# Doubling the edge batch from four tiles to eight, with one-hot storage, PSUM banks, pools and pipeline depths laid out again to fit

A Trainium2 kernel in Tile, reviewed for correctness before it was run.

## The reference

~~~python
import numpy as np
import jax
import jax.numpy as jnp
def _softmax(x, axis=-1):
    return jax.nn.softmax(x, axis=axis)
def _gelu(x):
    return jax.nn.gelu(x, approximate=True)
def _silu(x):
    return jax.nn.silu(x)
def _sigmoid(x):
    return jax.nn.sigmoid(x)
def _layernorm(x, axis=-1, eps=1e-05):
    m = jnp.mean(x, axis=axis, keepdims=True)
    v = jnp.var(x, axis=axis, keepdims=True)
    return (x - m) / jnp.sqrt(v + eps)
def _scatter_add(tgt, idx, src, axis=0):
    return tgt.at[idx].add(src)
def _segment_sum(src, seg, n):
    return jax.ops.segment_sum(src, seg, n)
kernel_name = 'mk_gnn_resnorm_d1_gnn_r8_db2771'
def setup_inputs(seed: int=0):
    np.random.seed(seed)
    _w = jnp.asarray
    def _rec_inputs():
        import jax
        import jax.numpy as jnp
        _gk = jax.random.key(seed)
        x = -0.000202 + 1 * jax.random.normal(jax.random.fold_in(_gk, 1), (6250, 128), jnp.float32)
        _s = jax.random.randint(jax.random.fold_in(_gk, 2), (100000,), 0, 6250, jnp.int32)
        _d = jax.random.randint(jax.random.fold_in(_gk, 3), (100000,), 0, 6250, jnp.int32)
        _loop = jnp.arange(6250, dtype=jnp.int32)
        src = jnp.concatenate([_s, _d, _loop])
        dst = jnp.concatenate([_d, _s, _loop])
        _o = jnp.argsort(dst, stable=True)
        src = src[_o]
        dst = dst[_o]
        edge_attr_128 = -6.47781e-05 + 0.999943 * jax.random.normal(jax.random.fold_in(_gk, 11), (206250, 128), jnp.float32)
        return (x, src, dst, edge_attr_128)
    x, src, dst, edge_attr_128 = _rec_inputs()
    def _L0_gnn_setup():
        import jax, jax.numpy as jnp
        import numpy as np
        N_NODES = 6250
        N_EDGES = 200000
        DIM_H = 128
        N_HEADS = 8
        OUT_DIM = DIM_H // N_HEADS
        key = jax.random.key(seed)
        ks = jax.random.split(key, 7)
        scale = 1.0 / np.sqrt(DIM_H)
        return {'h': jax.random.normal(ks[0], (N_NODES, DIM_H), dtype=jnp.float32), 'edge_attr': jax.random.normal(ks[1], (N_EDGES, DIM_H), dtype=jnp.float32), 'WQ': jax.random.normal(ks[2], (DIM_H, DIM_H), dtype=jnp.float32) * scale, 'WK': jax.random.normal(ks[3], (DIM_H, DIM_H), dtype=jnp.float32) * scale, 'WV': jax.random.normal(ks[4], (DIM_H, DIM_H), dtype=jnp.float32) * scale, 'WE': jax.random.normal(ks[5], (DIM_H, DIM_H), dtype=jnp.float32) * scale, 'edge_index': jax.random.randint(ks[6], (2, N_EDGES), 0, N_NODES, dtype=jnp.int64)}
    _L0_gnn_all = _L0_gnn_setup()
    _L0_gnn_in = {k: v for k, v in _L0_gnn_all.items() if k in ('WQ', 'WK', 'WV', 'WE')}
    del _L0_gnn_all
    return {'x': x, 'src': src, 'dst': dst, 'edge_attr_128': edge_attr_128, 'L0_gnn_WQ': _L0_gnn_in['WQ'], 'L0_gnn_WK': _L0_gnn_in['WK'], 'L0_gnn_WV': _L0_gnn_in['WV'], 'L0_gnn_WE': _L0_gnn_in['WE']}
def reference(x, src, dst, edge_attr_128, L0_gnn_WQ, L0_gnn_WK, L0_gnn_WV, L0_gnn_WE):
    import jax
    import jax.numpy as jnp
    def _L0_gnn_ref(h, edge_attr, WQ, WK, WV, WE, edge_index):
        import jax, jax.numpy as jnp
        import numpy as np
        N_NODES = 6250
        N_EDGES = 200000
        DIM_H = 128
        N_HEADS = 8
        OUT_DIM = DIM_H // N_HEADS
        N = h.shape[0]
        H, D = (N_HEADS, OUT_DIM)
        Qh = (h @ WQ).reshape(N, H, D)
        Kh = (h @ WK).reshape(N, H, D)
        Vh = (h @ WV).reshape(N, H, D)
        Eh = (edge_attr @ WE).reshape(-1, H, D)
        src, dst = (edge_index[0], edge_index[1])
        inv_sqrt_d = 1.0 / np.sqrt(D).astype(np.float32)
        score = jnp.einsum('ehd,ehd,ehd->eh', Kh[src], Qh[dst], Eh) * inv_sqrt_d
        score = jnp.exp(jnp.clip(score, -5.0, 5.0))
        msg = Vh[src] * score[:, :, None]
        wV = jax.ops.segment_sum(msg, dst, num_segments=N)
        Z = jax.ops.segment_sum(score, dst, num_segments=N)
        h_out = wV / (Z[:, :, None] + 1e-06)
        return h_out.reshape(N, H * D)
    edge_index = jnp.stack([src, dst])
    x = _layernorm(x + _L0_gnn_ref(x, edge_attr_128, L0_gnn_WQ, L0_gnn_WK, L0_gnn_WV, L0_gnn_WE, edge_index), axis=-1)
    return x
_drawn_inputs = setup_inputs
def setup_inputs(seed=0):
    import zlib
    import numpy as np
    out = dict(_drawn_inputs(seed))
    spreads = {}
    factors = {}
    for name, (base, spread) in spreads.items():
        noise = np.random.default_rng([zlib.crc32(name.encode()), seed]).standard_normal(out[name].shape)
        drawn = base * np.exp(spread * noise) if base else spread * noise
        out[name] = jnp.asarray(drawn.astype(out[name].dtype))
    for name, factor in factors.items():
        out[name] = (out[name] * factor).astype(out[name].dtype)
    return out
~~~

## The kernel before

This version passed the check below.

~~~python
from contextlib import ExitStack
import concourse.bass as bass
import concourse.tile as tile
from concourse import mybir
from concourse.bass import ds
from concourse._compat import with_exitstack
F32 = mybir.dt.float32
I32 = mybir.dt.int32
BF16 = mybir.dt.bfloat16
U8 = mybir.dt.uint8
AF = mybir.ActivationFunctionType
ALU = mybir.AluOpType
AX = mybir.AxisListType
P = 128
N, E, D, H, DH = 6250, 206250, 128, 8, 16
NT = (E + P - 1) // P
EPAD = NT * P
B = 4
G = 4
HW = 64
HALF = 16
DRIFT = 24
LEFT, RIGHT = 43, 128
XC = LEFT + N + RIGHT
MW = D + H
CH = 8
GB = 14
XB = 12
LOCK = XB + 6
STEP = 3
GLEAD = 2
OHB = (3, 5)
TAIL = 8
LAST = NT - TAIL
QL = N // P
HEAD = 132
NG = (NT + G - 1) // G
AHEAD = 2
EB = 6
SLAG = 2
WT = 8
RC = 16
NJ = (NT + WT - 1) // WT
QW = 42
QP = 3
QROWS = QP * QW
QLOOK = 3
QREG = 16
COL0 = 32
COLP = (13, 5)
COLA = (8, 13)
COLV = (8, 3)
COLL = 8
RING = 4096
SUMS = 8
XT_AT = RING + P
NB = (N + P - 1) // P
def cut_batches():
    out, t = [], 0
    while t < NT:
        k = B
        if t >= NT - TAIL:
            k = 2 if NT - t > 3 else 1
        out.append(range(t, t + k))
        t += k
    return out
def column_tiles():
    batches = cut_batches()
    at = (COL0 + k * COLP[0] // COLP[1] for k in range(len(batches)))
    return [batches[b][-1] for b in at if b < len(batches) and batches[b][-1] < NT - TAIL - 4 * B]
def pair_of(t):
    return (t // (2 * G), t // G % 2) if t < LAST else (NT, 1)
def pair_start(k):
    return (2 * k * G * N + NT // 2) // NT - DRIFT
def window_start(t):
    k, half = pair_of(t)
    return QL * P + HW if k == NT else pair_start(k) + HALF * half
def q_built(j):
    return min(NB, (j * N // NJ + 3 * P - 1) // P)
@with_exitstack
def edge_attention(ctx: ExitStack, tc: tile.TileContext, x, xT, srcT, srcC, dstT, dstB, dst0, bnd, lo, eaT,
                   wq, wkv, we, out, kv, qtab, qs, relD):
    nc = tc.nc
    cp = ctx.enter_context(tc.tile_pool(name="const", bufs=1))
    xT_sb = cp.tile([P, XC], F32, name="xT_sb")
    C0 = min(NT, HEAD)
    src_sb = [cp.tile([P, C0], I32, name="src0"), cp.tile([P, max(1, NT - C0)], I32, name="src1")]
    nc.sync.dma_start(src_sb[0], srcT[:, :C0])
    wkv_sb = cp.tile([D, 2 * D], F32, name="wkv_sb")
    nc.scalar.dma_start(wkv_sb, wkv)
    NX = 6
    cuts = [XC * i // NX for i in range(NX + 1)]
    for a, b in zip(cuts, cuts[1:]):
        nc.sync.dma_start(xT_sb[:, a:b], xT[:, a:b])
    wq_sb = cp.tile([D, D], F32, name="wq_sb")
    we_sb = cp.tile([D, D], F32, name="we_sb")
    nc.scalar.dma_start(we_sb, we)
    nc.scalar.dma_start(wq_sb, wq)
    dst_sb = cp.tile([P, NT], I32, name="dst_sb")
    rel = dst_sb.bitcast(F32)
    ones = cp.tile([P, 1], F32, name="ones")
    nc.vector.memset(ones, 1.0)
    iota_f = cp.tile([P, P], F32, name="iota_f")
    shift = cp.tile([P, 3 * P], F32, name="shift")
    ident = cp.tile([P, P], F32, name="ident")
    halves = [[cp.tile([P, B, P], F32, name=f"onehot{h}{i}") for i in range(OHB[h])] for h in range(2)]
    cnt_i = cp.tile([1, 1], I32, name="cnt_i")
    batches = cut_batches()
    nbat = len(batches)
    col_batches = [t // B for t in column_tiles()]
    col_half = (len(col_batches) + 1) // 2
    col_at = cp.tile([col_half, 2, P], I32, name="col_at")
    def src_col(t):
        return src_sb[0][:, t:t + 1] if t < C0 else src_sb[1][:, t - C0:t - C0 + 1]
    with ExitStack() as fast:
        ip = fast.enter_context(tc.tile_pool(name="init", bufs=1))
        nc.scalar.dma_start(dst_sb[:, :C0], dstT[:, :C0])
        lo_sb = ip.tile([P, NG], I32, name="lo_sb")
        nc.scalar.dma_start(lo_sb, lo)
        io_i = ip.tile([P, 3 * P], I32, name="io_i")
        nc.gpsimd.iota(io_i, pattern=[[1, 3 * P]], base=-P, channel_multiplier=-1)
        io2 = ip.tile([P, P], I32, name="io2")
        nc.gpsimd.iota(io2, pattern=[[1, P]], base=0, channel_multiplier=0)
        nc.vector.tensor_scalar(shift[:HW], io_i[:HW], 0, None, op0=ALU.is_equal)
        nc.vector.tensor_scalar(shift[HW:], io_i[HW:], HALF - HW, None, op0=ALU.is_equal)
        nc.vector.tensor_scalar(ident, io_i[:, P:2 * P], 0, None, op0=ALU.is_equal)
        for h in range(2):
            for tl in halves[h]:
                nc.vector.memset(tl[:, :, HW - HW * h:P - HW * h], 0.0)
        nc.vector.tensor_copy(iota_f, io2)
        dB_sb = [ip.tile([P, WT * P], I32, name="dB_sb", bufs=1)]
        nc.scalar.dma_start(dB_sb[0][:min(P, NJ)], dstB[:min(P, NJ)])
        bnd_c = ip.tile([P, (NJ + P - 1) // P], I32, name="bnd_c")
        nc.scalar.dma_start(bnd_c, bnd[1:].rearrange("o (g p) -> p (o g)", p=P))
        starts = ip.tile([1, NJ], I32, name="starts")
        nc.scalar.dma_start(starts, dst0)
        bnd_r = ip.tile([1, NJ], I32, name="bnd_r")
        nc.scalar.dma_start(bnd_r, bnd[:1, :NJ])
        nc.vector.tensor_tensor(starts, starts, bnd_r, op=ALU.min)
        nc.vector.tensor_scalar(starts, starts, QP, None, op0=ALU.mult)
        third = ip.tile([P, 1], I32, name="third")
        nc.gpsimd.iota(third, pattern=[[0, 1]], base=0, channel_multiplier=21846)
        nc.vector.tensor_scalar(third, third, 16, None, op0=ALU.arith_shift_right)
        node = ip.tile([P, 1], F32, name="node")
        nc.vector.tensor_copy(node, third)
        cn = ip.tile([P, 16], F32, name="cn")
        nc.vector.memset(cn, 0.0)
        counts = []
        def count(rows, cl, vals, hi):
            nc.vector.tensor_scalar(cl, vals, 0.0, float(hi), op0=ALU.max, op1=ALU.min)
            nc.vector.tensor_tensor(cl, cl, vals, op=ALU.is_equal)
            nc.vector.tensor_reduce(cn[:rows, len(counts):len(counts) + 1], cl, axis=AX.X, op=ALU.add)
            counts.append(rows)
        def from_window(i):
            a, k = i * P, min(P, NJ - i * P)
            if i == len(dB_sb):
                dB_sb.append(ip.tile([P, WT * P], I32, name="dB_sb", bufs=1))
                nc.sync.dma_start(dB_sb[i][:k], dstB[a:a + k])
            d = dB_sb[i]
            w = ip.tile([P, 1], F32, name="wq0", bufs=2)
            nc.vector.tensor_tensor(w[:k], d[:k, :1], bnd_c[:k, i:i + 1], op=ALU.min)
            r = ip.tile([P, WT * P], BF16, name="relq", bufs=1)
            nc.vector.tensor_scalar(r[:k], d[:k], w[:k], None, op0=ALU.subtract)
            nc.sync.dma_start(relD[a:a + k], r[:k])
            cl = wp.tile([P, WT * P], F32, name="clq", tag="kvst", bufs=2)
            count(k, cl[:k], r[:k], QW - 1)
        def relative(a, b):
            while a < b:
                g = a // G
                if a % G or b - a < G:
                    e = min(b, (g + 1) * G)
                    nc.vector.tensor_tensor(rel[:, a:e], dst_sb[:, a:e],
                                            lo_sb[:, g:g + 1].to_broadcast([P, e - a]), op=ALU.subtract)
                else:
                    e = b - (b - a) % G
                    k = (e - a) // G
                    nc.vector.tensor_tensor(
                        rel[:, a:e].rearrange("p (g t) -> p g t", t=G),
                        dst_sb[:, a:e].rearrange("p (g t) -> p g t", t=G),
                        lo_sb[:, g:g + k, None].to_broadcast([P, k, G]), op=ALU.subtract)
                a = e
        relative(0, C0)
        def late_loads():
            if NT > C0:
                nc.sync.dma_start(src_sb[1], srcT[:, C0:])
                nc.sync.dma_start(dst_sb[:, C0:], dstT[:, C0:])
        def count_inside():
            W = 4 * 2 * D
            for a in range(0, NT, W):
                e = min(NT, a + W)
                cl = wp.tile([P, W], F32, name="cl", tag="kvst", bufs=2)[:, :e - a]
                count(P, cl, rel[:, a:e], HW - 1)
            nc.vector.tensor_reduce(cn[:, :1], cn, axis=AX.X, op=ALU.add)
            pc = psT.tile([1, 1], F32, name="pc", tag="oT")
            nc.tensor.matmul(pc, cn[:, :1], ones, start=True, stop=True)
            nc.vector.tensor_copy(cnt_i, pc)
        gp = fast.enter_context(tc.tile_pool(name="gather", bufs=GB))
        ep = fast.enter_context(tc.tile_pool(name="edges", bufs=EB))
        wp = fast.enter_context(tc.tile_pool(name="work", bufs=3))
        sp = fast.enter_context(tc.tile_pool(name="sums", bufs=7))
        psE = fast.enter_context(tc.tile_pool(name="psE", bufs=1, space=bass.MemoryType.PSUM))
        psQ = fast.enter_context(tc.tile_pool(name="psQ", bufs=1, space=bass.MemoryType.PSUM))
        psT = fast.enter_context(tc.tile_pool(name="psT", bufs=2, space=bass.MemoryType.PSUM))
        psA = fast.enter_context(tc.tile_pool(name="psA", bufs=2, space=bass.MemoryType.PSUM))
        psX = fast.enter_context(tc.tile_pool(name="psX", bufs=1, space=bass.MemoryType.PSUM))
        iota_p = psX.tile([P, HW], F32, name="iota_p")
        exp_p = psX.tile([P, B, H], F32, name="exp_p")
        nc.vector.tensor_copy(iota_p, iota_f[:, :HW])
        def pair_bank(i, name, shape):
            pool, tag = ((psE, "eps"), (psT, "oT"), (psQ, "qps"), (psT, "oT"))[i % 4]
            return pool.tile(shape, F32, name=name, tag=tag)
        KB = 4
        def table(b0):
            st = wp.tile([P, KB, 2 * D], F32, name="kvst", bufs=2)
            blocks = range(b0, min(NB, b0 + KB))
            for b in blocks:
                n = min(P, N - b * P)
                ps = pair_bank(b, "kvacc", [P, 2 * D])
                made = nc.tensor.matmul(ps[:n], xT_sb[:, LEFT + b * P:LEFT + b * P + n], wkv_sb,
                                        start=True, stop=True)
                if b % 2:
                    nc.vector.tensor_copy(st[:n, b - b0, :], ps[:n])
                else:
                    nc.scalar.copy(st[:n, b - b0, :], ps[:n])
            full = [b for b in blocks if (b + 1) * P <= N]
            if full:
                nc.sync.dma_start(
                    kv[b0 * P:(b0 + len(full)) * P].rearrange("(b p) f -> p b f", p=P),
                    st[:, :len(full), :])
            if len(full) < len(blocks):
                b = blocks[-1]
                nc.sync.dma_start(kv[b * P:N], st[:N - b * P, b - b0, :])
            return made
        manual = []
        xbs, stores, norms, pending, waiting, ready, finished, loaded_x = {}, [], [], [], [], [], [], set()
        built, qwork, loaded, regs, rels = [], [], {}, [], {}
        def q_rows(q):
            n = min(P, N - q * P)
            ps = psT.tile([P, D], F32, name="qrows", tag="oT")
            nc.tensor.matmul(ps[:n], xT_sb[:, LEFT + q * P:LEFT + q * P + n], wq_sb, start=True, stop=True)
            yield ps
            st = wp.tile([P, QP, D], BF16, name="qst", bufs=2)
            r1 = wp.tile([P, D], F32, name="qr1", bufs=2)
            yield nc.vector.tensor_copy(st[:n, 0, :], ps[:n])
            yield nc.vector.tensor_tensor(r1[:n], ps[:n], st[:n, 0, :], op=ALU.subtract)
            yield nc.vector.tensor_copy(st[:n, 1, :], r1[:n])
            yield nc.vector.tensor_tensor(st[:n, 2, :], r1[:n], st[:n, 1, :], op=ALU.subtract)
            nc.sync.dma_start(qs[q * P * QP:(q * P + n) * QP].rearrange("(p s) f -> p s f", s=QP), st[:n])
            built.append(q)
        def build_q(until, now):
            while qwork or (now and len(built) < until):
                if not qwork:
                    qwork.append(q_rows(len(built)))
                if next(qwork[0], None) is None:
                    qwork.pop()
                if not now:
                    break
        def load_q(j):
            if j >= NJ or j in loaded:
                return
            if j % QREG == 0:
                regs[:] = nc.values_load_multi_w_load_instructions(
                    starts[0:1, j:min(NJ, j + QREG)], engines=(mybir.EngineType.SP,),
                    min_val=0, max_val=(N - QW) * QP,
                    skip_runtime_bounds_check_because="starts are bounded by bnd")[1]
            loaded[j] = wp.tile([QROWS, D], BF16, name="qw", bufs=QLOOK + 2)
            nc.sync.dma_start(loaded[j], qs[ds(regs[j % QREG], QROWS), :])
        def load_rel(c):
            if c in rels or c * RC >= NT:
                return
            n = min(RC, NT - c * RC) * P
            rels[c] = wp.tile([QROWS, RC * P], BF16, name="relb", bufs=2)
            nc.sync.dma_start(rels[c][:, :n], relD.rearrange("j e -> (j e)")[None, c * RC * P:c * RC * P + n]
                              .to_broadcast([QROWS, n]))
        chunks, aggs, sums, st8, expanded = {}, {}, {}, {}, {}
        def load_chunk(c):
            if c in chunks or c * CH >= NT:
                return
            n = min(CH, NT - c * CH) * P
            tl = ep.tile([P, CH * P], F32, name="ea")
            nc.sync.dma_start(tl[:, :n], eaT[:, c * CH * P:c * CH * P + n])
            chunks[c] = tl
        def ea_tiles(t, n):
            load_chunk(t // CH)
            j = t % CH * P
            return chunks[t // CH][:, j:j + n * P]
        def lag(b):
            return max(STEP, 12 - (b - LOCK) // 40)
        col_tiles, xT_bytes = {}, xT_sb.bitcast(U8)
        used = [0, 0]
        copied, projected = {}, []
        def columns(eng, b, share=1.0):
            size, runs = COLA if eng is nc.scalar else COLV
            first = 0 if eng is nc.scalar else COLA[0] * COLA[1]
            engine = mybir.EngineType.Activation if eng is nc.scalar else mybir.EngineType.DVE
            copy = eng.copy if eng is nc.scalar else eng.tensor_copy
            due = int((b - COL0 + COLL - 1 + share) * runs * COLP[1] / COLP[0] + 1e-6)
            while copied.get(engine, 0) < min(due, len(col_batches) * runs):
                k, j = divmod(copied.get(engine, 0), runs)
                copied[engine] = copied.get(engine, 0) + 1
                if k not in col_tiles:
                    col_tiles[k] = wp.tile([P, P], F32, name="xcol", bufs=4)
                to, j = col_tiles[k].bitcast(U8), first + j * size
                at = nc.values_load_multi_w_load_instructions(
                    col_at[k % col_half:k % col_half + 1, k // col_half, j:j + size], engines=(engine,),
                    min_val=XT_AT + 4 * LEFT, max_val=XT_AT + 4 * (LEFT + N - 1),
                    skip_runtime_bounds_check_because="edges name nodes")[1]
                for c in range(size):
                    copy(to[:, 4 * (j + c):4 * (j + c) + 4], xT_bytes[:, ds(at[c] - XT_AT, 4)])
        def project_columns(b):
            if b not in col_batches:
                return
            g = gathered[b]
            k = col_batches.index(b)
            pk = psT.tile([P, 2 * D], F32, name="colkv", tag="oT")
            nc.tensor.matmul(pk, col_tiles.pop(k), wkv_sb, start=True, stop=True)
            projected.append((g, pk))
        def place_columns():
            while projected:
                g, pk = projected.pop()
                nc.vector.tensor_copy(g[:, B - 1, :], pk)
        def gather(b, made=None):
            rows, f = (x, D) if b < XB else (kv, 2 * D)
            g = gp.tile([P, B, 2 * D], F32, name="kvrows")
            for i, t in enumerate(batches[b]):
                if b in col_batches and i == B - 1:
                    continue
                k = min(P, (E - t * P + 63) // 64 * 64)
                if k < P:
                    nc.vector.memset(g[k:, i, :], 0.0)
                ins = nc.gpsimd.indirect_dma_start(
                    out=g[:k, i, :f], out_offset=None, in_=rows,
                    in_offset=bass.IndirectOffsetOnAxis(ap=src_col(t)[:k], axis=0))
                if i == 0 and b >= LOCK:
                    made = expanded[b - lag(b)]
                if i == 0 and made is not None:
                    tc.add_manual_dep(ins.ins, made.ins.name,
                                      mybir.DependencyInfo(mybir.DependencyClass.Sync, mybir.DependencyReason.DATA),
                                      reason="gathers keep to TensorE's pace")
            return g
        def project(g, n):
            pt = psT.tile([P, B, P], F32, name="xtps", tag="oT")
            for i in range(n):
                nc.tensor.transpose(pt[:, i, :], g[:, i, :D], ident)
            xgT = wp.tile([P, B, P], F32, name="xgT", tag="kq", bufs=2)
            nc.scalar.copy(xgT[:, :n], pt[:, :n])
            for i in range(0, n, 2):
                k = min(2, n - i)
                pk = pair_bank(i // 2, "kvps", [P, 2, 2 * D])
                for j in range(k):
                    nc.tensor.matmul(pk[:, j, :], xgT[:, i + j, :], wkv_sb, start=True, stop=True)
                nc.scalar.copy(g[:, i:i + k, :], pk[:, :k, :])
        def stage_0(b):
            t0, n = batches[b][0], len(batches[b])
            half = pair_of(t0)[1]
            oh = halves[half][used[half] % OHB[half]]
            used[half] += 1
            nc.vector.tensor_tensor(oh[:, :n, HW * half:HW * half + HW],
                                    iota_p[:, None, :].to_broadcast([P, n, HW]),
                                    rel[:, t0:t0 + n, None].to_broadcast([P, n, HW]), op=ALU.is_equal)
            st8[b] = oh, None
        def stage_0t(b):
            t0, n = batches[b][0], len(batches[b])
            oh = st8[b][0]
            ohT = wp.tile([QROWS, B * P], BF16, name="onehotT", bufs=AHEAD + 2)
            e0 = t0 % RC * P
            nc.vector.tensor_scalar(ohT[:, :n * P], rels[t0 // RC][:, e0:e0 + n * P], node[:QROWS], None,
                                    op0=ALU.is_equal)
            st8[b] = oh, ohT
        def stage_a(b, g):
            t0, n = batches[b][0], len(batches[b])
            if b < XB:
                project(g, n)
            oh, ohT = st8.pop(b)
            pq = psQ.tile([P, B, D], F32, name="qps")
            for i in range(n):
                expanded[b] = nc.tensor.matmul(pq[:, i, :], ohT[:, i * P:i * P + P], loaded[t0 // WT],
                                               start=True, stop=True)
            pe = psE.tile([P, B, D], F32, name="eps")
            ea = ea_tiles(t0, n)
            for i in range(n):
                nc.tensor.matmul(pe[:, i, :], ea[:, i * P:i * P + P], we_sb, start=True, stop=True)
            st8[b] = [n, g, oh, pq, pe]
        def stage_b(b):
            n, g, oh, pq, pe = st8[b]
            t0 = wp.tile([P, B, D], F32, name="kq", bufs=2)
            nc.vector.tensor_tensor(t0[:, :n], g[:, :n, :D], pq[:, :n], op=ALU.mult)
            yield
            t1 = wp.tile([P, B, D], F32, name="kqe", bufs=2)
            nc.vector.tensor_tensor(t1[:, :n], t0[:, :n], pe[:, :n], op=ALU.mult)
            yield
            sc = wp.tile([P, B, H], F32, name="sc")
            nc.vector.tensor_reduce(sc[:, :n], t1[:, :n].rearrange("p b (h d) -> p b h d", h=H),
                                    axis=AX.X, op=ALU.add)
            yield
            nc.vector.tensor_scalar(sc[:, :n], sc[:, :n], -20.0, 20.0, op0=ALU.max, op1=ALU.min)
            st8[b] = [n, g, oh, sc]
        def weigh(b):
            n, g, oh, sc = st8[b]
            nc.scalar.activation(exp_p[:, :n], sc[:, :n], AF.Exp, scale=0.25)
            m = wp.tile([P, B, MW], F32, name="msg")
            nc.scalar.activation(m[:, :n, D:], sc[:, :n], AF.Exp, scale=0.25)
            st8[b] = [n, g, oh, m]
        def windows(q):
            return [(k, pair_start(k) - q * P) for k in range(min(NT, LAST + 2 * G - 1) // (2 * G))
                    if -HW - HALF < pair_start(k) - q * P < P]
        def add_windows(ps, q, first, stop):
            parts = windows(q)
            for i, (k, s) in enumerate(parts):
                nc.tensor.matmul(ps, shift[:, P - s:2 * P - s], sums[k // 2][:, k % 2],
                                 start=first and i == 0, stop=stop and i == len(parts) - 1)
        def finish(j):
            q = 2 * j
            ps = psT.tile([P, 2, MW], F32, name="finps", tag="oT")
            for i in range(2):
                add_windows(ps[:, i], q + i, True, True)
            fin = sp.tile([P, 2, MW], F32, name="fin", bufs=2)
            nc.scalar.copy(fin, ps)
            pending.append(layernorm(nc, sp, fin, xbs.pop(q), out, q, 2, stores))
        def messages(b):
            n, g, oh, m = st8[b]
            nc.vector.tensor_tensor(
                m[:, :n, :D].rearrange("p b (h d) -> p b h d", h=H),
                g[:, :n, D:].rearrange("p b (h d) -> p b h d", h=H),
                exp_p[:, :n, :, None].to_broadcast([P, n, H, DH]), op=ALU.mult)
        def stage_c(b):
            n, g, oh, m = st8.pop(b)
            for i in range(n):
                t = batches[b][i]
                k, half = pair_of(t)
                q = t * N // NT // P
                if q % 2 == 0 and q < NB and q not in loaded_x:
                    loaded_x.add(q)
                    xbs[q] = load_x(nc, sp, x, q, min(2, NB - q))
                final = k == NT
                u = k if final else k // 2
                first = u not in aggs
                if first:
                    aggs[u] = psA.tile([P, 2, MW], F32, name="agg")
                    if final:
                        add_windows(aggs[u][:, 0], QL, True, False)
                tail = k == NT if t == NT - 1 else pair_of(t + 1)[0] != k
                nc.tensor.matmul(aggs[u][:, 0 if final else k % 2], oh[:, i, :], m[:, i, :],
                                 start=not final and t % (2 * G) == 0, stop=tail)
                if tail and final:
                    norms.extend(waiting + pending)
                    waiting.clear()
                    pending.clear()
                    while norms:
                        fill()
                    norms.append(layernorm(nc, sp, aggs.pop(u)[:, :1], xbs.pop(QL), out, QL, 1, stores))
                elif tail and (k % 2 == 1 or t == LAST - 1):
                    sums[u] = sp.tile([P, 2, MW], F32, name="sum", bufs=SUMS)
                    nc.scalar.copy(sums[u][:, :k % 2 + 1], aggs.pop(u)[:, :k % 2 + 1])
                    while len(finished) < QL // 2 and all(v // 2 <= u for v, _ in windows(2 * len(finished) + 1)):
                        ready.append(len(finished))
                        finished.append(u)
        gathered = {b: gather(b) for b in range(2)}
        for b0 in range(0, NB, KB):
            made = table(b0)
            if b0 == 2 * KB:
                load_chunk(0)
            for b in range(len(gathered), min(XB, nbat)):
                if (b - 2 if b < 5 else b) * KB > b0:
                    break
                gathered[b] = gather(b, made=made)
        assert len(gathered) == min(XB, nbat)
        from_window(0)
        build_q(q_built(QLOOK + 2), True)
        nc.sync.dma_start(col_at, srcC.rearrange("(h p) e -> p h e", h=2))
        nc.vector.tensor_scalar(col_at, col_at, 4, XT_AT + 4 * LEFT, op0=ALU.mult, op1=ALU.add)
        load_rel(0)
        for j in range(QLOOK):
            load_q(j)
        qborn, now = [0], [0]
        def fill():
            if qwork and qborn[0] < now[0]:
                build_q(0, False)
            elif norms and next(norms[0], None) is None:
                norms.pop(0)
        held = []
        for b in range(nbat + 3):
            now[0] = b
            if b >= XB and not manual:
                manual.append(fast.enter_context(tc.manual_schedule()))
            held += [(b + SLAG, store) for store in stores]
            stores.clear()
            if held and (held[0][0] <= b or b >= nbat):
                held.pop(0)[1]()
            if b < nbat:
                load_chunk(batches[b][0] // CH + EB - 3)
                load_rel(batches[b][0] // RC + 1)
                load_q(batches[b][0] // WT + QLOOK)
                g = gathered.pop(b)
                if b == min(XB, nbat - 1):
                    late_loads()
                if b == min(XB + 8, nbat - 1):
                    relative(C0, NT)
                if b == 14:
                    from_window(1)
                if b == 0:
                    for i in range(AHEAD):
                        stage_0(i)
                        stage_0t(i)
                stage_a(b, g)
                if b + GLEAD < nbat and b + GLEAD not in gathered:
                    gathered[b + GLEAD] = gather(b + GLEAD)
                columns(nc.scalar, b, 0.5)
            norms.extend(waiting)
            waiting[:] = pending
            pending.clear()
            for j in ready:
                finish(j)
            ready.clear()
            steps = stage_b(b - 1) if 0 <= b - 1 < nbat else iter(())
            next(steps, None)
            if b + AHEAD < nbat:
                stage_0(b + AHEAD)
            fill()
            next(steps, None)
            if b + AHEAD < nbat:
                stage_0t(b + AHEAD)
            fill()
            next(steps, None)
            if 0 <= b - 2 < nbat:
                messages(b - 2)
            place_columns()
            if b < nbat:
                columns(nc.vector, b)
            fill()
            next(steps, None)
            fill()
            if 0 <= b - 1 < nbat:
                weigh(b - 1)
            if b < nbat:
                columns(nc.scalar, b)
            if 0 <= b - 2 < nbat:
                stage_c(b - 2)
            if b < nbat:
                project_columns(b + GLEAD)
                build_q(q_built(min(NJ - 1, batches[b][0] // WT + QLOOK + 2)), True)
                if not qwork and len(built) < q_built(
                        min(NJ - 1, batches[min(nbat - 1, b + 4)][0] // WT + QLOOK + 2)):
                    qwork.append(q_rows(len(built)))
                    next(qwork[0])
                    qborn[0] = b + 1
            if b == min(60, nbat):
                count_inside()
            if b == min(80, nbat + 1):
                inside = nc.values_load(cnt_i[0:1, 0:1], min_val=0, max_val=2 * EPAD,
                                        skip_runtime_bounds_check_because="two counts of EPAD edges")
        while norms:
            fill()
        for store in [f for _, f in held] + stores:
            store()
    with tc.If(inside != 2 * E):
        any_order(tc, x, xT_sb, srcT, dstT, eaT, wq_sb, we_sb, iota_f, out, kv, qtab)
@with_exitstack
def any_order(ctx, tc, x, xT_sb, srcT, dstT, eaT, wq_sb, we_sb, iota_f, out, kv, qtab):
    nc = tc.nc
    ap = ctx.enter_context(tc.tile_pool(name="any", bufs=1))
    lp = ctx.enter_context(tc.tile_pool(name="anyl", bufs=2))
    ps1 = ctx.enter_context(tc.tile_pool(name="anyps", bufs=2, space=bass.MemoryType.PSUM))
    for b in range(NB):
        n = min(P, N - b * P)
        ps = ps1.tile([P, D], F32, name="qtps")
        nc.tensor.matmul(ps[:n], xT_sb[:, LEFT + b * P:LEFT + b * P + n], wq_sb, start=True, stop=True)
        st = lp.tile([P, D], F32, name="qts")
        nc.scalar.copy(st[:n], ps[:n])
        nc.sync.dma_start(qtab[b * P:b * P + n], st[:n])
    acc = ap.tile([P, NB, MW], F32, name="acc")
    nc.vector.memset(acc, 0.0)
    with tc.For_i(0, NT, 1) as t:
        ea = lp.tile([P, P], F32, name="aea")
        nc.sync.dma_start(ea, eaT[:, ds(t * P, P)])
        si = lp.tile([P, 1], I32, name="asi")
        nc.sync.dma_start(si, srcT[:, ds(t, 1)])
        di = lp.tile([P, 1], I32, name="adi")
        nc.sync.dma_start(di, dstT[:, ds(t, 1)])
        df = lp.tile([P, 1], F32, name="adf")
        nc.vector.tensor_copy(df, di)
        qi = lp.tile([P, 1], I32, name="aqi")
        nc.vector.tensor_scalar(qi, df, 0.0, None, op0=ALU.max)
        g = lp.tile([P, 2 * D], F32, name="ag")
        nc.gpsimd.indirect_dma_start(out=g[:], out_offset=None, in_=kv,
                                     in_offset=bass.IndirectOffsetOnAxis(ap=si[:, 0:1], axis=0))
        gq = lp.tile([P, D], F32, name="agq")
        nc.gpsimd.indirect_dma_start(out=gq[:], out_offset=None, in_=qtab,
                                     in_offset=bass.IndirectOffsetOnAxis(ap=qi[:, 0:1], axis=0))
        pe = ps1.tile([P, D], F32, name="aeps")
        nc.tensor.matmul(pe, ea, we_sb, start=True, stop=True)
        nc.vector.tensor_tensor(gq, gq, g[:, :D], op=ALU.mult)
        nc.vector.tensor_tensor(gq, gq, pe, op=ALU.mult)
        sc = lp.tile([P, H], F32, name="asc")
        nc.vector.tensor_reduce(sc, gq.rearrange("p (h d) -> p h d", h=H), axis=AX.X, op=ALU.add)
        nc.vector.tensor_scalar(sc, sc, -20.0, 20.0, op0=ALU.max, op1=ALU.min)
        m = lp.tile([P, MW], F32, name="amsg")
        nc.scalar.activation(m[:, D:], sc, AF.Exp, scale=0.25)
        nc.vector.tensor_tensor(m[:, :D].rearrange("p (h d) -> p h d", h=H),
                                g[:, D:].rearrange("p (h d) -> p h d", h=H),
                                m[:, D:, None].to_broadcast([P, H, DH]), op=ALU.mult)
        dq = lp.tile([P, NB], F32, name="adq")
        nc.vector.tensor_scalar(dq, iota_f[:, :NB], -float(P), df, op0=ALU.mult, op1=ALU.add)
        oh = lp.tile([P, NB, P], F32, name="aoh", bufs=1)
        nc.vector.tensor_tensor(oh, iota_f[:, None, :].to_broadcast([P, NB, P]),
                                dq[:, :, None].to_broadcast([P, NB, P]), op=ALU.is_equal)
        for b0 in range(0, NB, 3):
            k = min(3, NB - b0)
            pa = ps1.tile([P, 3, MW], F32, name="aagg")
            for b in range(k):
                nc.tensor.matmul(pa[:, b, :], oh[:, b0 + b, :], m, start=True, stop=True)
            nc.vector.tensor_tensor(acc[:, b0:b0 + k, :], acc[:, b0:b0 + k, :], pa[:, :k, :], op=ALU.add)
    for b in range(NB):
        stores = []
        for _ in layernorm(nc, lp, acc[:, b:b + 1, :], load_x(nc, lp, x, b, 1), out, b, 1, stores):
            pass
        stores[0]()
def load_x(nc, sp, x, q, k):
    n = min(P, N - q * P)
    xb = sp.tile([P, k, D], F32, name="xb", bufs=2)
    nc.sync.dma_start(xb[:n], x[q * P:q * P + (k - 1) * P + n].rearrange("(b p) f -> p b f", p=n))
    return xb
def layernorm(nc, sp, agg, xb, out, q, k, stores):
    n = min(P, N - q * P)
    def new(name, *w):
        return sp.tile([P, k, *w], F32, name=name, bufs=2)
    rz, h, st, mv, v, y, vh, w = (new(*a) for a in (
        ("rz", H), ("h", D), ("st", 6), ("mv", 2), ("v", 1), ("y", 1), ("vh", 1), ("w", 1)))
    vec = nc.vector
    yield vec.tensor_scalar(rz[:n], agg[:n, :, D:], 1e-6, None, op0=ALU.add)
    yield vec.reciprocal(rz[:n], rz[:n])
    yield vec.tensor_tensor(h[:n].rearrange("p b (h d) -> p b h d", h=H),
                            agg[:n, :, :D].rearrange("p b (h d) -> p b h d", h=H),
                            rz[:n, :, :, None].to_broadcast([n, k, H, DH]), op=ALU.mult)
    yield vec.tensor_tensor(h[:n], h[:n], xb[:n], op=ALU.add)
    for i in range(k):
        yield vec.bn_stats(st[:n, i], h[:n, i])
    for i in range(k):
        yield vec.bn_aggr(mv[:n, i], st[:n, i])
    yield vec.tensor_scalar(v[:n], mv[:n, :, 1:2], 1e-5, None, op0=ALU.add)
    yield vec.tensor_scalar(y[:n].bitcast(I32), v[:n].bitcast(I32), -0.5, float(0x5F3759DF),
                            op0=ALU.mult, op1=ALU.add)
    yield vec.tensor_scalar(vh[:n], v[:n], -0.5, None, op0=ALU.mult)
    for _ in range(3):
        yield vec.tensor_tensor(w[:n], y[:n], y[:n], op=ALU.mult)
        yield vec.tensor_tensor(w[:n], w[:n], vh[:n], op=ALU.mult)
        yield vec.scalar_tensor_tensor(y[:n], w[:n], 1.5, y[:n], op0=ALU.add, op1=ALU.mult)
    for i in range(k):
        yield vec.tensor_scalar(h[:n, i], h[:n, i], mv[:n, i, 0:1], y[:n, i], op0=ALU.subtract, op1=ALU.mult)
    stores.append(lambda: nc.sync.dma_start(
        out[q * P:q * P + (k - 1) * P + n].rearrange("(b p) f -> p b f", p=n), h[:n]))
def kernel(x, src, dst, edge_attr_128, L0_gnn_WQ, L0_gnn_WK, L0_gnn_WV, L0_gnn_WE):
    import numpy as np
    import concourse.bacc as bacc
    from concourse.bass_utils import run_bass_kernel_spmd
    x = np.ascontiguousarray(x)
    src, dst, ea = np.asarray(src), np.asarray(dst), np.asarray(edge_attr_128)
    xT = np.zeros((D, XC), x.dtype)
    xT[:, LEFT:LEFT + N] = x.T
    srcT = np.zeros(EPAD, src.dtype)
    srcT[:E] = src
    dstT = np.full(EPAD, -1, dst.dtype)
    dstT[:E] = dst
    eaT = np.zeros((D, EPAD), ea.dtype)
    eaT[:, :E] = ea.T
    arrays = {
        "x": x,
        "xT": xT,
        "srcT": np.ascontiguousarray(srcT.reshape(NT, P).T),
        "srcC": np.ascontiguousarray(srcT.reshape(NT, P)[(column_tiles() + [0])[:(len(column_tiles()) + 1) // 2 * 2]]),
        "dstT": np.ascontiguousarray(dstT.reshape(NT, P).T),
        "dstB": np.concatenate([dstT, np.full(NJ * WT * P - EPAD, -1, dst.dtype)]).reshape(NJ, WT * P),
        "dst0": np.ascontiguousarray(dstT[None, ::WT * P]),
        "bnd": np.broadcast_to(
            np.array([min(N, P * q_built(j)) - QW for j in range((NJ + P - 1) // P * P)], np.int32),
            (2, (NJ + P - 1) // P * P)).copy(),
        "lo": np.ascontiguousarray(np.broadcast_to(
            np.array([window_start(g * G) for g in range(NG)], np.int32), (P, NG))),
        "eaT": eaT,
        "wq": np.ascontiguousarray(L0_gnn_WQ),
        "wkv": np.ascontiguousarray(np.concatenate([np.asarray(L0_gnn_WK), np.asarray(L0_gnn_WV)], 1)),
        "we": np.ascontiguousarray(L0_gnn_WE),
    }
    nc = bacc.Bacc("TRN2", target_bir_lowering=False, num_devices=1, dynamic_dma_scratch_size=RING)
    args = {k: nc.dram_tensor(k, a.shape, mybir.dt.from_np(a.dtype), kind="ExternalInput").ap()
            for k, a in arrays.items()}
    args["out"] = nc.dram_tensor("out", (N, D), F32, kind="ExternalOutput").ap()
    args["kv"] = nc.dram_tensor("kv", (N, 2 * D), F32, kind="Internal").ap()
    args["qs"] = nc.dram_tensor("qs", (N * QP, D), BF16, kind="Internal").ap()
    args["relD"] = nc.dram_tensor("relD", (NJ, WT * P), BF16, kind="Internal").ap()
    args["qtab"] = nc.dram_tensor("qtab", (N, D), F32, kind="Internal").ap()
    with tile.TileContext(nc) as tc:
        edge_attention(tc, **args)
    r = run_bass_kernel_spmd(nc, [arrays], core_ids=[0])
    return r.results[0]["out"]
~~~

## The change

The change processes eight 128-edge tiles per pipeline trip instead of four, so that each VectorE and ScalarE instruction covers twice the data and fixed per-instruction costs are paid half as often. The score and query accumulators grow to two PSUM banks each. To pay for that, the aggregate becomes one persistent bank used in alternating halves, and the iota and exp tiles share a bank. One-hot tiles take a zero-padded layout that serves both window halves by slicing. Pool depths, gather lead and the column-copy schedule are scaled to the longer trip, and the product is computed in place to save SBUF.

~~~diff
--- before.py
+++ after.py
@@ -14,53 +14,53 @@
 P = 128
 N, E, D, H, DH = 6250, 206250, 128, 8, 16
 NT = (E + P - 1) // P
 EPAD = NT * P
-B = 4
+B = 8
 G = 4
 HW = 64
 HALF = 16
 DRIFT = 24
 LEFT, RIGHT = 43, 128
 XC = LEFT + N + RIGHT
 MW = D + H
 CH = 8
-GB = 14
-XB = 12
-LOCK = XB + 6
-STEP = 3
-GLEAD = 2
-OHB = (3, 5)
+GB = 8
+XB = 6
+LOCK = XB + 3
+STEP = 2
+GLEAD = 1
+OHB = 5
 TAIL = 8
 LAST = NT - TAIL
 QL = N // P
 HEAD = 132
 NG = (NT + G - 1) // G
-AHEAD = 2
-EB = 6
-SLAG = 2
+AHEAD = 1
+EB = 5
+SLAG = 1
 WT = 8
 RC = 16
 NJ = (NT + WT - 1) // WT
 QW = 42
 QP = 3
 QROWS = QP * QW
 QLOOK = 3
 QREG = 16
-COL0 = 32
-COLP = (13, 5)
-COLA = (8, 13)
-COLV = (8, 3)
-COLL = 8
+COL0 = 16
+COLP = (6, 5)
+COLA = (8, 12)
+COLV = (8, 4)
+COLL = 5
 RING = 4096
-SUMS = 8
+SUMS = 16
 XT_AT = RING + P
 NB = (N + P - 1) // P
 def cut_batches():
     out, t = [], 0
     while t < NT:
-        k = B
-        if t >= NT - TAIL:
+        k = B if t + B <= LAST else G
+        if t >= LAST:
             k = 2 if NT - t > 3 else 1
         out.append(range(t, t + k))
         t += k
     return out
@@ -102,9 +102,9 @@
     nc.vector.memset(ones, 1.0)
     iota_f = cp.tile([P, P], F32, name="iota_f")
     shift = cp.tile([P, 3 * P], F32, name="shift")
     ident = cp.tile([P, P], F32, name="ident")
-    halves = [[cp.tile([P, B, P], F32, name=f"onehot{h}{i}") for i in range(OHB[h])] for h in range(2)]
+    onehots = [cp.tile([P, HW + B * P], F32, name=f"onehot{i}") for i in range(OHB)]
     cnt_i = cp.tile([1, 1], I32, name="cnt_i")
     batches = cut_batches()
     nbat = len(batches)
     col_batches = [t // B for t in column_tiles()]
@@ -123,11 +123,11 @@
         nc.gpsimd.iota(io2, pattern=[[1, P]], base=0, channel_multiplier=0)
         nc.vector.tensor_scalar(shift[:HW], io_i[:HW], 0, None, op0=ALU.is_equal)
         nc.vector.tensor_scalar(shift[HW:], io_i[HW:], HALF - HW, None, op0=ALU.is_equal)
         nc.vector.tensor_scalar(ident, io_i[:, P:2 * P], 0, None, op0=ALU.is_equal)
-        for h in range(2):
-            for tl in halves[h]:
-                nc.vector.memset(tl[:, :, HW - HW * h:P - HW * h], 0.0)
+        for tl in onehots:
+            nc.vector.memset(tl[:, :HW], 0.0)
+            nc.vector.memset(tl[:, HW:].rearrange("p (t n) -> p t n", n=P)[:, :, HW:], 0.0)
         nc.vector.tensor_copy(iota_f, io2)
         dB_sb = [ip.tile([P, WT * P], I32, name="dB_sb", bufs=1)]
         nc.scalar.dma_start(dB_sb[0][:min(P, NJ)], dstB[:min(P, NJ)])
         bnd_c = ip.tile([P, (NJ + P - 1) // P], I32, name="bnd_c")
@@ -200,12 +200,13 @@
         sp = fast.enter_context(tc.tile_pool(name="sums", bufs=7))
         psE = fast.enter_context(tc.tile_pool(name="psE", bufs=1, space=bass.MemoryType.PSUM))
         psQ = fast.enter_context(tc.tile_pool(name="psQ", bufs=1, space=bass.MemoryType.PSUM))
         psT = fast.enter_context(tc.tile_pool(name="psT", bufs=2, space=bass.MemoryType.PSUM))
-        psA = fast.enter_context(tc.tile_pool(name="psA", bufs=2, space=bass.MemoryType.PSUM))
+        psA = fast.enter_context(tc.tile_pool(name="psA", bufs=1, space=bass.MemoryType.PSUM))
         psX = fast.enter_context(tc.tile_pool(name="psX", bufs=1, space=bass.MemoryType.PSUM))
-        iota_p = psX.tile([P, HW], F32, name="iota_p")
-        exp_p = psX.tile([P, B, H], F32, name="exp_p")
+        bank = psX.tile([P, HW + B * H], F32, name="bank")
+        iota_p, exp_p = bank[:, :HW], bank[:, HW:].rearrange("p (b h) -> p b h", h=H)
+        agg = psA.tile([P, 2, MW], F32, name="agg")
         nc.vector.tensor_copy(iota_p, iota_f[:, :HW])
         def pair_bank(i, name, shape):
             pool, tag = ((psE, "eps"), (psT, "oT"), (psQ, "qps"), (psT, "oT"))[i % 4]
             return pool.tile(shape, F32, name=name, tag=tag)
@@ -284,11 +285,10 @@
             load_chunk(t // CH)
             j = t % CH * P
             return chunks[t // CH][:, j:j + n * P]
         def lag(b):
-            return max(STEP, 12 - (b - LOCK) // 40)
+            return max(STEP, 6 - (b - LOCK) // 20)
         col_tiles, xT_bytes = {}, xT_sb.bitcast(U8)
-        used = [0, 0]
         copied, projected = {}, []
         def columns(eng, b, share=1.0):
             size, runs = COLA if eng is nc.scalar else COLV
             first = 0 if eng is nc.scalar else COLA[0] * COLA[1]
@@ -338,36 +338,35 @@
                                       mybir.DependencyInfo(mybir.DependencyClass.Sync, mybir.DependencyReason.DATA),
                                       reason="gathers keep to TensorE's pace")
             return g
         def project(g, n):
-            pt = psT.tile([P, B, P], F32, name="xtps", tag="oT")
-            for i in range(n):
-                nc.tensor.transpose(pt[:, i, :], g[:, i, :D], ident)
-            xgT = wp.tile([P, B, P], F32, name="xgT", tag="kq", bufs=2)
-            nc.scalar.copy(xgT[:, :n], pt[:, :n])
-            for i in range(0, n, 2):
-                k = min(2, n - i)
-                pk = pair_bank(i // 2, "kvps", [P, 2, 2 * D])
-                for j in range(k):
-                    nc.tensor.matmul(pk[:, j, :], xgT[:, i + j, :], wkv_sb, start=True, stop=True)
-                nc.scalar.copy(g[:, i:i + k, :], pk[:, :k, :])
+            for a in range(0, n, G):
+                h = min(G, n - a)
+                pt = psT.tile([P, G, P], F32, name="xtps", tag="oT")
+                for i in range(h):
+                    nc.tensor.transpose(pt[:, i, :], g[:, a + i, :D], ident)
+                xgT = wp.tile([P, G, P], F32, name="xgT", tag="kq", bufs=2)
+                nc.scalar.copy(xgT[:, :h], pt[:, :h])
+                for i in range(0, h, 2):
+                    k = min(2, h - i)
+                    pk = pair_bank(i // 2, "kvps", [P, 2, 2 * D])
+                    for j in range(k):
+                        nc.tensor.matmul(pk[:, j, :], xgT[:, i + j, :], wkv_sb, start=True, stop=True)
+                    nc.scalar.copy(g[:, a + i:a + i + k, :], pk[:, :k, :])
         def stage_0(b):
             t0, n = batches[b][0], len(batches[b])
-            half = pair_of(t0)[1]
-            oh = halves[half][used[half] % OHB[half]]
-            used[half] += 1
-            nc.vector.tensor_tensor(oh[:, :n, HW * half:HW * half + HW],
+            tl = onehots[b % OHB]
+            nc.vector.tensor_tensor(tl[:, HW:].rearrange("p (t n) -> p t n", n=P)[:, :n, :HW],
                                     iota_p[:, None, :].to_broadcast([P, n, HW]),
                                     rel[:, t0:t0 + n, None].to_broadcast([P, n, HW]), op=ALU.is_equal)
-            st8[b] = oh, None
+            st8[b] = tl, None
         def stage_0t(b):
             t0, n = batches[b][0], len(batches[b])
-            oh = st8[b][0]
-            ohT = wp.tile([QROWS, B * P], BF16, name="onehotT", bufs=AHEAD + 2)
+            ohT = wp.tile([QROWS, B * P], BF16, name="onehotT", bufs=2)
             e0 = t0 % RC * P
             nc.vector.tensor_scalar(ohT[:, :n * P], rels[t0 // RC][:, e0:e0 + n * P], node[:QROWS], None,
                                     op0=ALU.is_equal)
-            st8[b] = oh, ohT
+            st8[b] = st8[b][0], ohT
         def stage_a(b, g):
             t0, n = batches[b][0], len(batches[b])
             if b < XB:
                 project(g, n)
@@ -385,30 +384,30 @@
             n, g, oh, pq, pe = st8[b]
             t0 = wp.tile([P, B, D], F32, name="kq", bufs=2)
             nc.vector.tensor_tensor(t0[:, :n], g[:, :n, :D], pq[:, :n], op=ALU.mult)
             yield
-            t1 = wp.tile([P, B, D], F32, name="kqe", bufs=2)
+            t1 = t0
             nc.vector.tensor_tensor(t1[:, :n], t0[:, :n], pe[:, :n], op=ALU.mult)
             yield
-            sc = wp.tile([P, B, H], F32, name="sc")
+            sc = wp.tile([P, B, H], F32, name="sc", bufs=2)
             nc.vector.tensor_reduce(sc[:, :n], t1[:, :n].rearrange("p b (h d) -> p b h d", h=H),
                                     axis=AX.X, op=ALU.add)
             yield
             nc.vector.tensor_scalar(sc[:, :n], sc[:, :n], -20.0, 20.0, op0=ALU.max, op1=ALU.min)
             st8[b] = [n, g, oh, sc]
         def weigh(b):
             n, g, oh, sc = st8[b]
             nc.scalar.activation(exp_p[:, :n], sc[:, :n], AF.Exp, scale=0.25)
-            m = wp.tile([P, B, MW], F32, name="msg")
+            m = wp.tile([P, B, MW], F32, name="msg", bufs=2)
             nc.scalar.activation(m[:, :n, D:], sc[:, :n], AF.Exp, scale=0.25)
             st8[b] = [n, g, oh, m]
         def windows(q):
             return [(k, pair_start(k) - q * P) for k in range(min(NT, LAST + 2 * G - 1) // (2 * G))
                     if -HW - HALF < pair_start(k) - q * P < P]
         def add_windows(ps, q, first, stop):
             parts = windows(q)
             for i, (k, s) in enumerate(parts):
-                nc.tensor.matmul(ps, shift[:, P - s:2 * P - s], sums[k // 2][:, k % 2],
+                nc.tensor.matmul(ps, shift[:, P - s:2 * P - s], sums[k],
                                  start=first and i == 0, stop=stop and i == len(parts) - 1)
         def finish(j):
             q = 2 * j
             ps = psT.tile([P, 2, MW], F32, name="finps", tag="oT")
@@ -432,37 +431,34 @@
                 if q % 2 == 0 and q < NB and q not in loaded_x:
                     loaded_x.add(q)
                     xbs[q] = load_x(nc, sp, x, q, min(2, NB - q))
                 final = k == NT
-                u = k if final else k // 2
-                first = u not in aggs
-                if first:
-                    aggs[u] = psA.tile([P, 2, MW], F32, name="agg")
-                    if final:
-                        add_windows(aggs[u][:, 0], QL, True, False)
+                u = (LAST - 1) // (2 * G) + 1 if final else k
+                if final and t == LAST:
+                    add_windows(agg[:, u % 2], QL, True, False)
                 tail = k == NT if t == NT - 1 else pair_of(t + 1)[0] != k
-                nc.tensor.matmul(aggs[u][:, 0 if final else k % 2], oh[:, i, :], m[:, i, :],
+                nc.tensor.matmul(agg[:, u % 2], oh[:, i * P + HW - HW * half:][:, :P], m[:, i, :],
                                  start=not final and t % (2 * G) == 0, stop=tail)
                 if tail and final:
                     norms.extend(waiting + pending)
                     waiting.clear()
                     pending.clear()
                     while norms:
                         fill()
-                    norms.append(layernorm(nc, sp, aggs.pop(u)[:, :1], xbs.pop(QL), out, QL, 1, stores))
-                elif tail and (k % 2 == 1 or t == LAST - 1):
-                    sums[u] = sp.tile([P, 2, MW], F32, name="sum", bufs=SUMS)
-                    nc.scalar.copy(sums[u][:, :k % 2 + 1], aggs.pop(u)[:, :k % 2 + 1])
-                    while len(finished) < QL // 2 and all(v // 2 <= u for v, _ in windows(2 * len(finished) + 1)):
+                    norms.append(layernorm(nc, sp, agg[:, u % 2:u % 2 + 1], xbs.pop(QL), out, QL, 1, stores))
+                elif tail:
+                    sums[k] = sp.tile([P, MW], F32, name="sum", bufs=SUMS)
+                    nc.scalar.copy(sums[k], agg[:, k % 2])
+                    while len(finished) < QL // 2 and all(v <= k for v, _ in windows(2 * len(finished) + 1)):
                         ready.append(len(finished))
-                        finished.append(u)
-        gathered = {b: gather(b) for b in range(2)}
+                        finished.append(k)
+        gathered = {0: gather(0)}
         for b0 in range(0, NB, KB):
             made = table(b0)
             if b0 == 2 * KB:
                 load_chunk(0)
             for b in range(len(gathered), min(XB, nbat)):
-                if (b - 2 if b < 5 else b) * KB > b0:
+                if (2 * b - 1 if b < 3 else 2 * b + 1) * KB > b0 and b0 + KB < NB:
                     break
                 gathered[b] = gather(b, made=made)
         assert len(gathered) == min(XB, nbat)
         from_window(0)
@@ -493,11 +489,11 @@
                 load_q(batches[b][0] // WT + QLOOK)
                 g = gathered.pop(b)
                 if b == min(XB, nbat - 1):
                     late_loads()
-                if b == min(XB + 8, nbat - 1):
+                if b == min(XB + 4, nbat - 1):
                     relative(C0, NT)
-                if b == 14:
+                if b == 7:
                     from_window(1)
                 if b == 0:
                     for i in range(AHEAD):
                         stage_0(i)
@@ -516,18 +512,21 @@
             next(steps, None)
             if b + AHEAD < nbat:
                 stage_0(b + AHEAD)
             fill()
+            fill()
             next(steps, None)
             if b + AHEAD < nbat:
                 stage_0t(b + AHEAD)
+            fill()
             fill()
             next(steps, None)
             if 0 <= b - 2 < nbat:
                 messages(b - 2)
             place_columns()
             if b < nbat:
                 columns(nc.vector, b)
+            fill()
             fill()
             next(steps, None)
             fill()
             if 0 <= b - 1 < nbat:
@@ -539,15 +538,15 @@
             if b < nbat:
                 project_columns(b + GLEAD)
                 build_q(q_built(min(NJ - 1, batches[b][0] // WT + QLOOK + 2)), True)
                 if not qwork and len(built) < q_built(
-                        min(NJ - 1, batches[min(nbat - 1, b + 4)][0] // WT + QLOOK + 2)):
+                        min(NJ - 1, batches[min(nbat - 1, b + 2)][0] // WT + QLOOK + 2)):
                     qwork.append(q_rows(len(built)))
                     next(qwork[0])
                     qborn[0] = b + 1
-            if b == min(60, nbat):
+            if b == min(30, nbat):
                 count_inside()
-            if b == min(80, nbat + 1):
+            if b == min(40, nbat + 1):
                 inside = nc.values_load(cnt_i[0:1, 0:1], min_val=0, max_val=2 * EPAD,
                                         skip_runtime_bounds_check_because="two counts of EPAD edges")
         while norms:
             fill()
~~~

## The check

The check is the build for the chip, then a run in the instruction-level simulator with its race detector on. The run must end, and the outputs must be finite and agree with the reference within bounds. The ways it can end:

A. it passes
B. a data race: two accesses to the same memory (SBUF, PSUM or DRAM) that nothing orders, a PSUM bank conflict among them
C. a semaphore race: a wait that different increments can meet, or an increment or clear that is not ordered with a wait and can change what the wait sees
D. deadlock or hang: instructions wait on each other for ever, whether the build finds the cycle, the simulator stops, or the run times out
E. NaN or inf turns up in an output or on the way
F. wrong values: finite, but they differ from the reference by more than the check allows
G. a read of memory that was never written or still holds another tile's data, or an access out of bounds
H. the build refuses the kernel: no space, an operand or instruction that the hardware rules do not allow, or a check of the builder such as low-precision accumulation
I. the chip stops the program with an error

## The review, before the run

**Geometry, safe.** NT = 1612 and LAST = 1604. There are 200 batches of 8, one of 4, then 2, 2, 2, 1, 1, so nbat = 206. A full batch equals one `pair_of` pair, one CH chunk and one WT row, and never crosses an RC block.

**One-hot layout, safe.** `oh[:, i * P + HW - HW * half:][:, :P]` takes one-hot then zeros for half 0. For half 1 it takes the preceding zeros then the one-hot. The last slice, i = 7 in half 1, ends at 1024, within the tile's 1088 = HW + B*P. A tile is rewritten five batches later, after `stage_c` has read it.

**PSUM space, safe.** psE 2, psQ 2, psT 2, psA 1 and psX 1 make exactly 8 banks. Each matmul output stays within one bank.

**Shared banks, safe.** `agg` and `bank` are single tiles, so Tile orders same-bank accesses. All matmuls of pair k are issued before pair k+1 sets `start`. The final group uses half 1 (u = 201), and no later start clears its bits.

**SBUF, tight.** const is about 66.1 KB, init 11.7, gather 65.5, edges 20.5, work 43.8 and sums 15.6. With the ring that is about 227.4 KB of 229.4 KB.

**Columns, safe.** There are 150 column tiles, and 96 + 32 columns fill each. At most four `xcol` tiles are live against `bufs=4`. Projection lands before `stage_b` needs the rows.

**Rings, safe.**
- `sums` needs about 11 of 16 slots.
- `qw`, `ea`, `relb`, `msg` and `onehotT` each find their previous reader in an earlier trip.
- `expanded[b - lag(b)]` always exists.

**Numerics, safe.** `t1 = t0` is an exact elementwise overlap.

**Least trusted: `project` in trips 1 to 5 and the tag `kq`.** `project` now loops twice for n = 8. Each pass allocates `xgT = wp.tile([P, G, P], F32, name="xgT", tag="kq", bufs=2)`. `stage_b` allocates `t0 = wp.tile([P, B, D], F32, name="kq", bufs=2)` in the same tag. In trip b the code runs `stage_a(b, g)` before the first step of `stage_b(b - 1)`. The first writes to `kq` are therefore ordered xgT(b,0), xgT(b,1), t0(b-1), over two slots. Previously one trip had only xgT(b), t0(b-1), which fits.

Take trip 1:
- t0(0) is third in line, so it needs at least xgT(1,0) released.
- xgT(1,0) is released only after its matmuls. Those for i = 0 write `pair_bank(0)`, which is `(psE, "eps")`, a pool with `bufs=1`.
- That slot belongs to pe(0), written in `stage_a(0)`, until its only reader has run: `nc.vector.tensor_tensor(t1[:, :n], t0[:, :n], pe[:, :n], op=ALU.mult)`.
- That instruction reads t0(0), which has no slot yet.

The cycle is t0(0) → xgT(1,0) → kvps in eps → pe(0) → t0(0).

Reordering does not open it. The i = 2 matmuls go to psT and can run, but xgT(1,0) still waits for i = 0. xgT(1,1) has its own i = 0 matmuls queued on eps behind those. t0(0) cannot overtake xgT(1,1), because tiles of one tag are first written in code order. Trip 0 escapes because no earlier pe is live. Trip 1 comes before `manual_schedule` begins, and the scheduler should find the stall at build time. A third `kq` slot would not fit: it costs 4 KB and about 2 KB is free. Separate storage for `xgT`, or a bank other than eps for its output, would break the cycle.

The main doubt is whether the scheduler lets t0(0) go first. The slot-order rule says it does not.

Chances: A 0.12, B 0.03, C 0.01, D 0.74, E 0.01, F 0.02, G 0.02, H 0.04, I 0.01.

Forecast: D.

## The result

The version deadlocked.

~~~text
DeadlockException: Deadlock detected!
Tile relb_863 (needed by I-864, InstDMACopy from kernel.py::274) is waiting for a slot of tag 'relb' (without tag= or offset=, a tile's tag is its name) of pool 'work' (bufs=2); all of that tag's slots are held by relb_574, relb_700.
Tile kvrows_1149 (needed by I-1152, InstDMACopy from kernel.py::331) is waiting for a slot of tag 'kvrows' (without tag= or offset=, a tile's tag is its name) of pool 'gather' (bufs=8); all of that tag's slots are held by kvrows_1066, kvrows_159, kvrows_212, kvrows_267, kvrows_348, kvrows_401, kvrows_454, kvrows_990.
Tile onehotT_756 (needed by I-757, InstTensorScalarPtr from kernel.py::366) is waiting for a slot of tag 'onehotT' (without tag= or offset=, a tile's tag is its name) of pool 'work' (bufs=2); all of that tag's slots are held by onehotT_630, onehotT_690.
Tile qw_781 (needed by I-782, InstDMACopy from kernel.py::268) is waiting for a slot of tag 'qw' (without tag= or offset=, a tile's tag is its name) of pool 'work' (bufs=5); all of that tag's slots are held by qw_568, qw_570, qw_576, qw_634, qw_702.
Tile qps_666 (needed by I-667, InstMatmult from kernel.py::376) is waiting for a slot of tag 'qps' (without tag= or offset=, a tile's tag is its name) of pool 'psQ' (bufs=1); all of that tag's slots are held by qps_611.
Tile kvps_643 (needed by I-644, InstMatmult from kernel.py::353) is waiting for a slot of tag 'eps' of pool 'psE' (bufs=1); all of that tag's slots are held by eps_620.
Tile ea_861 (needed by I-862, InstDMACopy from kernel.py::282) is waiting for a slot of tag 'ea' (without tag= or offset=, a tile's tag is its name) of pool 'edges' (bufs=5); all of that tag's slots are held by ea_572, ea_632, ea_676, ea_698, ea_779.
Tile kq_686 (needed by I-687, InstTensorTensor from kernel.py::386) is waiting for a slot of tag 'kq' (without tag= or offset=, a tile's tag is its name) of pool 'work' (bufs=2); all of that tag's slots are held by xgT_641, xgT_656.
If the tiles on a line above must be live at the same time, raise bufs= for their tag or give some of them another tag.
  line 691, in kernel: with tile.TileContext(nc) as tc:
~~~

## The repair

A later version passed the same check. Against the failing version:

~~~diff
--- before.py
+++ after.py
@@ -344,7 +344,7 @@
                 pt = psT.tile([P, G, P], F32, name="xtps", tag="oT")
                 for i in range(h):
                     nc.tensor.transpose(pt[:, i, :], g[:, a + i, :D], ident)
-                xgT = wp.tile([P, G, P], F32, name="xgT", tag="kq", bufs=2)
+                xgT = wp.tile([P, G, P], F32, name="xgT", tag="kvst", bufs=2)
                 nc.scalar.copy(xgT[:, :h], pt[:, :h])
                 for i in range(0, h, 2):
                     k = min(2, h - i)
@@ -538,7 +538,7 @@
             if b < nbat:
                 project_columns(b + GLEAD)
                 build_q(q_built(min(NJ - 1, batches[b][0] // WT + QLOOK + 2)), True)
-                if not qwork and len(built) < q_built(
+                if b > XB and not qwork and len(built) < q_built(
                         min(NJ - 1, batches[min(nbat - 1, b + 2)][0] // WT + QLOOK + 2)):
                     qwork.append(q_rows(len(built)))
                     next(qwork[0])
~~~

## Which parts matter

Each of these was run through the same check:

- only the part of the repair at lines 347 to 347 (from `xgT = wp.tile([P, G, P], F32, name="xgT", tag="kq", bufs=2)`) of the failing version: passed the check
- only the part of the repair at lines 541 to 541 (from `if not qwork and len(built) < q_built(`) of the failing version: deadlocked, as before

## Why

The fault is in `project`, in the line `xgT = wp.tile([P, G, P], F32, name="xgT", tag="kq", bufs=2)`. With batches of eight tiles and passes of `G` = 4, the loop `for a in range(0, n, G):` runs that line twice in each of trips 0 to 5. `stage_b` takes its product from the same tag: `t0 = wp.tile([P, B, D], F32, name="kq", bufs=2)`. In trip b, `stage_a(b, g)` comes before the first step of `stage_b(b - 1)`. The tag's two slots therefore meet xgT, xgT, t0 in that order.

The message's numbers can be counted out.
- `qps_611`, eight matmuls, `eps_620` and eight more matmuls end at 628.
- The next number, 629, is the `stage_0` instruction before `onehotT_630`. No `kq` tile lies between 628 and 629, so no `stage_b` ran there. That is trip 0, and `eps_620` is batch 0's `pe`.
- Trip 1 follows: `ea_632`, `qw_634`, `xgT_641`, `kvps_643`, `xgT_656`, `qps_666`, `ea_676`, and then `kq_686`, which is batch 0's `t0`.

In code order, with holder before waiter:
1. `eps_620` holds the single `eps` slot. The later `kvps_643` is the first pass's `pair_bank(0, ...)`, which is `(psE, "eps")`, and it waits for that slot.
2. `eps_620` is released only after `nc.vector.tensor_tensor(t1[:, :n], t0[:, :n], pe[:, :n], op=ALU.mult)`, which needs `t0`, that is `kq_686`.
3. `xgT_641` and `xgT_656` hold both `kq` slots. The later `kq_686` waits for one of them.
4. `xgT_641` is released only after its matmuls into `kvps_643`. `xgT_656` has matmuls on `eps` behind those.

That closes the cycle: `kq_686`, `xgT_641`, `kvps_643`, `eps_620`, `kq_686`. In the earlier version a trip made one `xgT`, so the product got the other slot.

The other lines of the message follow from this. `qps_666` waits for `qps_611`, which the `t0` multiply reads. `onehotT_756` waits for `onehotT_630`, whose matmuls write `qps_666`. The waits on `relb`, `kvrows`, `qw` and `ea` are prefetches of later trips, piled up behind batches that cannot advance.

The repair at line 347 moves `xgT` to `tag="kvst"`. Run alone, it passed. It is a cure: `kvps_643` still waits for batch 0's `pe`, but `t0` now finds a `kq` slot, so both multiplies run and `eps` is freed. The `kvst` slots add no cycle. Their other users are `table` and `from_window(0)` before the loop, `from_window(1)` at trip 7 and `count_inside` at trip 30, while `project` ends with trip 5. They cost no space either, because a `kvst` slot is 4 KB per partition and `xgT` takes 2 KB.

The `b > XB and` at line 541 has nothing to do with the fault. Run alone, it deadlocked as before. The arithmetic agrees: `q_built(5)` is 4 and is built before the loop, and the guarded condition compares 4 with `q_built(7)` = 4 in trip 0 and `q_built(8)` = 4 in trip 1. It first holds at the end of trip 2, where `q_built(9)` = 5. What that line is for is not settled by the evidence.

## On a chip

No program came out of the build, so nothing reached a chip. The cycle is real for the slot order the code fixes: if those waits were emitted, the engines would stall, since the Trainium skill's page "Debugging Trainium Hangs" lists an unsatisfiable set of dependencies or semaphore waits as a cause of kernel hangs. No run on a chip is shown.

## The review in hindsight

The review named the cause and the right letter. The deciding step was listing the first writes to `kq` in code order as "xgT(b,0), xgT(b,1), t0(b-1), over two slots", and then asking what each holder needs before it lets go. That led through `eps` back to `t0(0)`, the chain whose two slot waits the tool reported. Comparing with the earlier version, one `xgT` per trip, showed why the change mattered.

One remark on the remedy is too wide: "or a bank other than eps for its output, would break the cycle". Output placed in `qps` would meet `qps_611`, which is released only by the `t0` multiply itself, so the same cycle would close (not run). The other remedy it named, separate storage for `xgT`, is the one that passed. Its statement that a third `kq` slot would not fit rests on its own SBUF sum and was not run.

## What to carry to other kernels

When a change makes a helper allocate more tiles per trip, list every user of each shared tag in the order of first writes and count them against `bufs`. For each holder, ask what must run before its release, and whether that passes through a bank held by the previous batch, whose reader needs the waiter. A deadlock message may also list prefetch tags stuck behind the cycle. Look for the few lines whose holders and waiters form a ring, move one tile to storage that is idle in that phase, and check that storage's users in the same way.
